# A change to a kernel

A Trainium2 kernel in raw Bass. Each change is traced through the code before it is run; then its result is given, and at the end why.

## The inputs

From the reference program:

~~~python
kernel_name = 'mk_seq_postln_d2_jaxref_r8_128fe3'
~~~

The reference program's inputs, by name, type and shape:

~~~text
L0_attn_x: float32 [16, 256, 128]
L0_attn_Wqkv: float32 [128, 384]
L0_attn_Wproj: float32 [128, 128]
L0_attn_bproj: float32 [128]
L0_attn_q_scale: float32 [8]
L0_attn_k_scale: float32 [8]
L0_ffn_gate_w: float32 [16, 128]
L0_ffn_w1: float32 [16, 128, 512]
L0_ffn_w2: float32 [16, 512, 128]
L1_attn_Wq: float32 [128, 128]
L1_attn_Wk: float32 [128, 128]
L1_attn_Wv: float32 [128, 1024]
L1_attn_Wo: float32 [1024, 128]
L1_ffn_cn_w1: float32 [128, 128]
L1_ffn_cn_b1: float32 [128]
L1_ffn_cn_w2: float32 [128, 64]
L1_ffn_cn_b2: float32 [64]
L1_ffn_cn_w3: float32 [64, 32]
L1_ffn_cn_b3: float32 [32]
L1_ffn_cn_w4: float32 [32, 1]
L1_ffn_cn_b4: float32 [1]
L1_ffn_gc_w1: float32 [128, 64]
L1_ffn_gc_b1: float32 [64]
L1_ffn_gc_w2: float32 [64, 32]
L1_ffn_gc_b2: float32 [32]
L1_ffn_gc_w3: float32 [32, 1]
L1_ffn_gc_b3: float32 [1]
L1_ffn_adaptive_range: float32 [1]
~~~

## The kernel

This version passes the check below. Parts that the changes do not touch are left out, as marked.

~~~python
from contextlib import ExitStack
import concourse.bass as bass
from concourse import mybir
FP32 = mybir.dt.float32
BF16 = mybir.dt.bfloat16
I32 = mybir.dt.int32
U32 = mybir.dt.uint32
ALU = mybir.AluOpType
ACT = mybir.ActivationFunctionType
AX = mybir.AxisListType
P = 128
B, N, C = 16, 256, 128
NB = N // P
T = B * N
# ... lines 15 to 17 left out
QUADS = H // 4
# ... lines 19 to 21 left out
E, FF = 16, 512
CAP = int(1.25 * T / E)
CAP += CAP % 2
SLOTS = E * CAP
FC = FF // P
class Steps:
    def __init__(self, eng, sem, per_batch):
        self.eng, self.sem, self.per_batch = eng, sem, per_batch
# ... lines 30 to 32 left out
    def did(self, ins):
        ins.then_inc(self.sem, 1)
        self.n += 1
    def wait(self):
        self.eng.wait_ge(self.sem, self.base + self.n)
    def end(self):
        assert self.n == self.per_batch, (self.n, self.per_batch)
# ... lines 40 to 45 left out
    for sem, value in waits:
        at_least(eng, sem, value)
def pipelined(eng, step, ahead, behind, total=B, unroll=2, first=0):
    lo, hi = max(behind, first), total - ahead
    hi -= (hi - lo) % unroll
    for b in range(-ahead, lo):
        step(b, b // unroll, b % unroll)
    with eng.Fori(0, (hi - lo) // unroll) as turn:
        for b in range(lo, lo + unroll):
            step(turn * unroll + b, turn + b // unroll, b % unroll)
    for b in range(hi, total + behind):
        step(b, b // unroll, b % unroll)
def real(b):
    return not isinstance(b, int) or 0 <= b < B
def unrolled(step, ahead, behind):
    for b in range(-ahead, B + behind):
        step(b, b // 2, b % 2)
Q_PARTS = (0, 1, 2, 0, 1, 0)
K_PARTS = (0, 0, 0, 1, 1, 2)
SLOT_LOADS = 2 * len(Q_PARTS)
RINGS = 3
P_RING = 4
X2_RING = 8
def load_slots(eng, part, parts, q_ring, k_ring, loaded, queries=True, keys=True):
    for slot, (of_q, of_k) in enumerate(zip(Q_PARTS, K_PARTS)):
        if queries and of_q == part:
            eng.dma_start(q_ring[slot:P:8, :, :], parts[:, part, 0:N]).then_inc(loaded, 16)
# ... lines 73 to 78 stand in the diff
        sem = lambda name: ctx.enter_context(nc.semaphore(name))
        self.k = k
        self.iota_base = sb("iota_base", [P, E], I32)
        self.iota_back = sb("iota_back", [P, E], I32)
        self.iota_dump = sb("iota_dump", [P, T // P], I32)
        self.gate_rows = sb("gate_rows", [E, C], FP32)
        self.ks = sb("ks_rep", [P, HD], FP32)
        self.small = sb("bound_parts", [P, 4], FP32)
        self.filled, self.cut, self.loaded = sem("filled"), sem("cut"), sem("loaded")
        self.gate_in, self.gate_turned, self.gate_set, self.made = (sem(n) for n in ("gate_in", "gate_turned", "gate_set", "const_step"))
    def loads(self, sp, gate_w, q_scale, k_scale):
        k = self.k
        sp.dma_start(self.gate_rows[:, :], gate_w).then_inc(self.gate_in, 16)
        sp.dma_start(k["qks"][:, :], q_scale[None, :].broadcast_to([P, HD])).then_inc(self.loaded, 16)
        sp.dma_start(self.ks[:, :], k_scale[None, :].broadcast_to([P, HD])).then_inc(self.loaded, 16)
    def shapes(self, pool):
        k = self.k
        pool.memset(k["ident"][:, :], 0.0).then_inc(self.filled, 1)
        pool.wait_ge(self.filled, 1)
        pool.affine_select(out=k["ident"][:, :], in_=k["ident"][:, :], compare_op=ALU.not_equal, fill=1.0,
                           base=0, pattern=[[-1, P]], channel_multiplier=1).then_inc(self.cut, 1)
        pool.memset(k["tri_bf"][:, :], 1.0).then_inc(self.filled, 1)
        pool.memset(k["corner"][:, :], 0.0).then_inc(self.filled, 1)
        pool.iota(self.iota_base[:, :], pattern=[[CAP, E]], base=0, channel_multiplier=0).then_inc(self.filled, 1)
        pool.iota(self.iota_back[:, :], pattern=[[-1, E]], base=E, channel_multiplier=0).then_inc(self.filled, 1)
        pool.iota(self.iota_dump[:, :], pattern=[[P, T // P]], base=SLOTS, channel_multiplier=1).then_inc(self.filled, 1)
        pool.wait_ge(self.filled, 6)
        pool.affine_select(out=k["tri_bf"][:, :], in_=k["tri_bf"][:, :], compare_op=ALU.is_ge, fill=0.0,
                           base=0, pattern=[[1, P]], channel_multiplier=-1).then_inc(self.cut, 1)
        pool.wait_ge(self.cut, 2)
        for half in range(2):
            rows = k["corner"][64 * half:64 * half + 64, :].rearrange("p (a b) -> p a b", b=P)
# ... lines 111 to 121 left out
    def fills(self, dve):
# ... lines 123 to 126 left out
        s.did(dve.memset(k["ones_bf"][:, :].bitcast(I32), 0x3F803F80))
        s.did(dve.memset(k["minus_half"][:, :], -0.5))
    def rest(self, dve, ps):
# ... lines 130 to 133 left out
        s.did(dve.tensor_copy(k["ident_bf"][:, :], k["ident"][:, :]))
# ... lines 135 to 152 left out
def l0_layer(nc, k, x, Wqkv, Wproj, bproj, gate_w, q_scale, k_scale, w1, w2, x1_d, disp_d):
    SC = 4 * N
    CHUNKS = QUADS * NB
# ... lines 156 to 159 left out
    VG = C + E
    def v_first(j):
        return VQ * j - VW * (j % 2)
    with ExitStack() as ctx:
        sb = lambda name, shape, dt: ctx.enter_context(nc.sbuf_tensor("l0_" + name, shape, dt))
        pb = lambda name, shape, dt: ctx.enter_context(nc.psum_tensor("l0_" + name, shape, dt))
        sem = lambda name: ctx.enter_context(nc.semaphore("l0_" + name))
        two = range(2)
        w_qkv = sb("w_qkv", [P, 3 * C], FP32)
        w_val = sb("w_val", [P, VG], FP32)
        w_proj = sb("w_proj", [P, VG], FP32)
# ... lines 171 to 198 left out
        logits = sb("logits", [P, NB, E], FP32)
        top = sb("top", [P, NB], FP32)
        below = k["x3"][:, 0:T // P * E // C, :].rearrange("p a b -> p (a b)").rearrange("p (n e) -> p n e", e=E)
        cand = sb("cand", [P, NB, E], FP32)
        first = sb("first", [P, NB], FP32)
        hot_bf = sb("hot_bf", [P, NB, E], BF16)
        slots = sb("slots", [P, NB, E], FP32)
        choices = sb("choices", [P, NB, E], FP32)
        picked = sb("picked", [P, NB], FP32)
        above = sb("above", [P, T // P], FP32)
        apart = sb("apart", [P, NB], FP32)
        moved = sb("moved", [P, NB], FP32)
        esum = sb("esum", [P, T // P], FP32)
        prob = sb("prob", [P, T // P], FP32)
        sidx = [sb(f"sidx{i}", [P, NB], U32) for i in two]
        ps_s = [pb(f"ps_s{i}", [P, SC], FP32) for i in two]
        ps_o = pb("ps_o", [P, 2 * N], FP32)
        ps_a = [pb(f"ps_a{i}", [P, 512], FP32) for i in two]
        ps_b = pb("ps_b", [P, 512], FP32)
        w_qkv_in, w_in, cleared, w_val_set = (sem(n) for n in ("w_qkv_in", "w_in", "cleared", "w_val_set"))
        v_ones, weight_step = sem("v_ones"), sem("weight_step")
        x_in, xr_in = [sem(f"x_in{i}") for i in two], [sem(f"xr_in{i}") for i in range(3)]
        xT_ps, xT_sb, qk_ps, sq_sb, v_ps, v_sb = (sem(n) for n in ("xT_ps", "xT_sb", "qk_ps", "sq_sb", "v_ps", "v_sb"))
        norm_step, qkT_ps, hi_sb = (sem(n) for n in ("norm_step", "qkT_ps", "hi_sb"))
        split_step, lo_sb = sem("split_step"), sem("lo_sb")
        stacks_in = [sem(f"stacks_in{i}") for i in range(RINGS)]
        scores_ps, probs_sb, pv_done, o_out = (sem(n) for n in ("scores_ps", "probs_sb", "pv_done", "o_out"))
# ... lines 226 to 231 stand in the diff
        x1_out, sent = [sem(f"x1_out{i}") for i in two], [sem(f"sent{i}") for i in two]
        block = ctx.enter_context(nc.Block())
        NORM, SPLIT, ATT, LN, POW, GATE, RANK = 11 + 2 * NB, 2, 2, 1 + 2 * NB + NB, 2, 6, 9
        KEYS = NORM - 2 * NB
        CONTEXT_AT = 1
        STATS = 1 + 2 * NB
        V_OUT = NB
        W_IN = 16 * (2 + 2 * 4)
        ring_full = lambda b: (b // RINGS + 1) * 16 * SLOT_LOADS
        def rows(dram, b):
            return dram[b * N:(b + 1) * N, :].rearrange("(j p) c -> p j c", p=P)
        @block.sync
        def _(sp):
            def zero_slots(first, last):
                for n in range(first, last):
                    part = disp_d[n * 5 * P:(n + 1) * 5 * P, :].rearrange("(p a) c -> p (a c)", a=5)
                    sp.dma_start(part, k["zeros"][:, :]).then_inc(disp_zero, 16)
            ZEROS = SLOTS // (5 * P)
            def expert_weights(n):
                e, second = divmod(n, 2)
                if second:
                    sp.dma_start(k["w2"][e], w2[e].rearrange("(f p) c -> p f c", p=P)).then_inc(k["w2_in"][e], 16)
                else:
                    sp.dma_start(k["w1"][e], w1[e]).then_inc(k["w1_in"][e], 16)
            sp.dma_start(xin[0][:, :, :], rows(x, 0)).then_inc(x_in[0], 16)
            sp.dma_start(w_qkv[:, :], Wqkv).then_inc(w_qkv_in, 16)
            const.loads(sp, gate_w, q_scale, k_scale)
            sp.dma_start(xin[1][:, :, :], rows(x, 1)).then_inc(x_in[1], 16)
            sp.wait_ge(const.made, 1)
            zero_slots(0, ZEROS)
            def step(b, hb, p):
                o = 1 - p
                if real(b + 4) and b + 4 >= 2:
                    sp.wait_ge(xT_ps, b + 3)
                    sp.dma_start(xin[p][:, :, :], rows(x, b + 4)).then_inc(x_in[p], 16)
                if real(b + 1):
                    if real(b - 2):
                        sp.wait_ge(ln_step, (b - 2) * LN + 1)
                    sp.dma_start(xr[(b + 1) % 3][:, :, :], rows(x, b + 1)).then_inc(xr_in[(b + 1) % 3], 16)
                if 2 <= b < 2 + 2 * len(k["w1"]):
                    expert_weights(b - 2)
                if real(b + 2):
                    i = (b + 2) % RINGS
                    if b + 2 < RINGS:
                        sp.wait_ge(cleared, 2 * RINGS)
                    else:
                        sp.wait_ge(scores_ps, (b + 3 - RINGS) * CHUNKS)
                    sp.wait_ge(hi_sb, b + 3)
                    load_slots(sp, 0, parts[p], q_ring[i], k_ring[i], stacks_in[i])
                    sp.wait_ge(split_step, (b + 3) * SPLIT)
                    load_slots(sp, 1, parts[p], q_ring[i], k_ring[i], stacks_in[i])
                    sp.wait_ge(lo_sb, b + 3)
                    load_slots(sp, 2, parts[p], q_ring[i], k_ring[i], stacks_in[i])
                if real(b - 1):
                    sp.wait_ge(ln_step, b * LN)
                    sp.dma_start(rows(x1_d, b - 1), x1[o][:, :, :]).then_inc(x1_out[o], 16)
# ... lines 288 to 296 stand in the diff
        def _(pe):
            ident, ident_bf = k["ident"], k["ident_bf"]
            def scores(b, p, c):
                j, kb = divmod(c, NB)
                i = b % RINGS
                if c == 0:
                    pe.wait_ge(stacks_in[i], ring_full(b))
                at_least(pe, probs_sb, b * CHUNKS + c - 1)
                for e in two:
                    for r in two:
                        g, half = 2 * r + e, slice(64 * r, 64 * r + 64)
                        last = pe.matmul(ps_s[c % 2][:, g * N:(g + 1) * N], k_ring[i][half, 2 * j + e, kb * P:(kb + 1) * P],
                                         q_ring[i][half, 2 * j + e, :], start=True, stop=True)
                last.then_inc(scores_ps, 1)
            def context(b, p, c):
                j, kb = divmod(c, NB)
                t, u = divmod(j, 2)
                if c == 0:
                    if b == 0:
                        pe.wait_ge(v_ones, 4)
                    at_least(pe, o_out, b)
                    pe.wait_ge(v_sb, (b + 1) * V_OUT)
                pe.wait_ge(probs_sb, b * CHUNKS + c + 1)
                for g in range(4):
                    f = v_first(j) + 32 * g
                    last = pe.matmul(ps_o[32 * g:32 * g + 32, t * N:(t + 1) * N], vpad[p][:, kb, f:f + 32],
                                     probs[c % RING][:, g * N:(g + 1) * N],
                                     start=u == 0 and kb == 0, stop=u == 1 and kb == NB - 1)
                last.then_inc(pv_done, 1)
            def values(b):
                pe.wait_ge(xT_sb, min(b + 3, B))
                at_least(pe, norm_step, min(b + 2, B) * NORM)
                for j in range(NB):
# ... lines 330 to 335 stand in the diff
                    if c < CHUNKS - 1 and real(b):
                        scores(b, p, c + 1)
                    if c == 0 and real(b + 2):
                        pe.wait_ge(xT_sb, b + 3)
                        if real(b + 1):
                            pe.wait_ge(split_step, (b + 1) * SPLIT + 1)
                        at_least(pe, v_sb, (b + 1) * V_OUT)
                        at_least(pe, of_x_in, b + 1)
                        if b == -2:
                            pe.wait_ge(w_qkv_in, 16)
                        for j in range(NB):
                            last = pe.matmul(ps_a[j][:, 0:2 * C], xT[(b + 2) % 3][:, j * P:(j + 1) * P], w_qkv[:, 0:2 * C],
                                             start=True, stop=True)
                        last.then_inc(qk_ps, 1)
                        if b == -2:
                            const.sum_gate(pe, ps_b)
                        if b == -1:
                            pe.wait_ge(w_in, W_IN)
                            pe.wait_ge(const.gate_set, 1)
                            pe.transpose(ps_b[:, 0:P], w_proj[:, 0:C], ident[:, :]).then_inc(fold_ps, 1)
                            pe.wait_ge(fold_sb, 2)
                            pe.matmul(ps_b[:, 0:E], attT[:, 0:P], k["gate_T"][:, :], start=True, stop=True)
                            pe.matmul(ps_b[:, E:2 * E], attT[:, P:2 * P], k["gate_T"][:, :], start=True, stop=True)\
                              .then_inc(fold_ps, 1)
                    if c == CONTEXT_AT and real(b - 1):
                        pe.wait_ge(o_out, b)
                        if b == 1:
                            pe.wait_ge(fold_sb, 4)
                        at_least(pe, rank_step, (b - 2) * RANK + 2)
                        for q in range(NB):
                            for t in range(2):
# ... lines 367 to 372 stand in the diff
                        context(b, p, c - 1)
                    if c == 6 and b == -1:
                        scores(0, 0, 0)
                    if c == 6 and real(b + 2):
                        pe.wait_ge(norm_step, (b + 3) * NORM)
                        for n in range(2 * NB):
                            s, j = divmod(n, NB)
                            last = pe.transpose(ps_a[0][:, n * P:(n + 1) * P], qkn[p][:, j, s * C:(s + 1) * C], ident[:, :])
                        last.then_inc(qkT_ps, 1)
                    if c == 6 and real(b + 3):
                        pe.wait_ge(x_in[o], ((b + 3) // 2 + 1) * 16)
                        if b == -3:
                            pe.wait_ge(const.cut, 1)
                        for j in range(NB):
                            last = pe.transpose(ps_a[1][:, j * P:(j + 1) * P], xin[o][:, j, :], ident[:, :])
                        last.then_inc(xT_ps, 1)
                        if b == -3:
                            const.turn_gate(pe, ps_b)
                    if c == CONTEXT_AT + 1 and real(b - 1):
                        pe.wait_ge(att_step, b * ATT)
# ... lines 393 to 419 stand in the diff
            act.wait_ge(const.made, 1)
            act.activation(probs[0][:, 0:1], k["zeros"][:, 0:1], ACT.Exp).then_inc(table_in, 1)
            for i in two:
                halves = vpad[i][:, :, :].rearrange("p j n -> p (j n)").rearrange("p (u n) -> p u n", u=2)
                act.activation(halves, k["zeros"][:, 0:halves.shape[2]].unsqueeze(1).broadcast_to([P, 2, halves.shape[2]]), ACT.Copy)\
                   .then_inc(v_ones, 1)
            act.wait_ge(v_ones, 2)
            act.wait_ge(const.made, 2)
            for i in two:
                dens = vpad[i][:, :, :].rearrange("p j (q g w) -> p (j q) g w", q=QUADS, w=VW)[:, :, 0:8:2, HD]
                act.activation(dens, k["ones"][:, 0:4 * NB * QUADS].rearrange("p (n g) -> p n g", g=4), ACT.Copy).then_inc(v_ones, 1)
            def exponentials(b, c):
                act.wait_ge(scores_ps, b * CHUNKS + c + 1)
                at_least(act, pv_done, b * CHUNKS + c + 1 - RING)
                if b == 0 and c == 0:
                    act.wait_ge(table_in, 1)
                    act.wait_ge(k["constants_set"], 1)
                act.activation(probs[c % RING][:, :], ps_s[c % 2][:, :], ACT.Exp, bias=k["minus_bound"][:, :],
                               scale=SCALE).then_inc(probs_sb, 1)
            def values_out(b):
                act.wait_ge(v_ps, b + 1)
                at_least(act, pv_done, (b - 1) * CHUNKS)
                for j in range(NB):
                    dst = vpad[b % 2][:, j, :].rearrange("p (q g w) -> p q g w", q=QUADS, w=VW)
                    act.activation(dst[:, :, 0:8:2, 0:HD],
                                   ps_a[1][:, j * VG:j * VG + C].rearrange("p (q g w) -> p q g w", q=QUADS, w=HD),
                                   ACT.Copy).then_inc(v_sb, 1)
                at_least(act, gate_step, (b - 4) * GATE + 1)
                act.activation(of_x[b % 4][:, :, :],
                               ps_a[1][:, 0:NB * VG].rearrange("p (j c) -> p j c", c=VG)[:, :, C:VG],
                               ACT.Copy).then_inc(of_x_in, 1)
            def step(b, hb, p):
                o = 1 - p
                for c in range(CHUNKS):
                    if c == 1 and real(b + 2):
# ... lines 455 to 459 left out
                        if b == -1:
# ... lines 461 to 463 left out
                            act.activation(attT[:, 0:P], ps_b[:, 0:P], ACT.Copy).then_inc(fold_sb, 1)
                            act.wait_ge(fold_ps, 2)
                            act.activation(w_proj[:, C:VG], ps_b[:, 0:E], ACT.Copy).then_inc(fold_sb, 1)
                            act.activation(gate_bias[:, :], ps_b[:, E:2 * E], ACT.Copy).then_inc(fold_sb, 1)
                    if c < CHUNKS - 1 and real(b):
                        exponentials(b, c + 1)
                    if c == 6 and b == -1:
                        exponentials(0, 0)
                    if c == 6 and real(b + 2):
                        act.wait_ge(qkT_ps, b + 3)
                        if real(b):
                            act.wait_ge(stacks_in[b % RINGS], ring_full(b))
                        act.activation(parts[p][:, 0, :], ps_a[0][:, :], ACT.Copy).then_inc(hi_sb, 1)
                    if c == 6 and real(b + 3):
                        act.wait_ge(xT_ps, b + 4)
                        at_least(act, v_ps, b + 1)
                        act.activation(xT[(b + 3) % 3][:, :], ps_a[1][:, 0:N], ACT.Copy).then_inc(xT_sb, 1)
                    if c == CONTEXT_AT + 1 and real(b - 1):
                        act.wait_ge(attT_ps, b)
                        at_least(act, proj_ps, b - 1)
                        act.activation(attT[:, :], ps_b[:, 0:N], ACT.Copy).then_inc(attT_sb, 1)
                    if c == CHUNKS - 1 and real(b + 1):
                        if b == -1:
                            act.wait_ge(v_ones, 4)
                        else:
                            exponentials(b + 1, 0)
                        values_out(b + 1)
                    if c == CHUNKS - 1 and real(b):
                        act.wait_ge(pv_done, (b + 1) * CHUNKS)
                        at_least(act, oT_ps, b)
                        act.activation(o_sb[:, :], ps_o[:, :], ACT.Copy).then_inc(o_out, 1)
# ... lines 495 to 500 stand in the diff
            for i in range(RINGS):
                dve.memset(q_ring[i][:, :, :].bitcast(FP32), 0.0).then_inc(cleared, 1)
            const.rest(dve, ps_b)
            dve.wait_ge(k["constants_set"], 1)
            dve.wait_ge(w_qkv_in, 16)
            dve.tensor_copy(w_val[:, 0:C].rearrange("p (q r w) -> p q r w", q=QUADS, r=2),
                            w_qkv[:, 2 * C:3 * C].rearrange("p (r q w) -> p q r w", q=QUADS, r=2)).then_inc(w_val_set, 1)
            before, dump = k["slots_before"], k["dump"]
            norm, split, attn = Steps(dve, norm_step, NORM), Steps(dve, split_step, SPLIT), Steps(dve, att_step, ATT)
            ln, gate, route = Steps(dve, ln_step, LN), Steps(dve, gate_step, GATE), Steps(dve, rank_step, RANK)
            over = lambda a, n: a.unsqueeze(2).broadcast_to([P, a.shape[1], n])
            each = lambda a: a.unsqueeze(1).broadcast_to([P, NB, a.shape[1]])
            def roots(b):
                s = norm
                s.wait()
                s.did(dve.tensor_scalar(nr_y[:, :].bitcast(I32), ms[:, :].bitcast(I32), -0.5, GUESS, ALU.mult, ALU.add))
                s.wait()
                s.did(dve.tensor_tensor(rms[:, :], ms[:, :], nr_y[:, :], ALU.mult))
                s.wait()
                s.did(dve.tensor_tensor(nr_t[:, :], rms[:, :], nr_y[:, :], ALU.mult))
                s.wait()
                s.did(dve.scalar_tensor_tensor(nr_y[:, :], nr_t[:, :], -3.0, nr_y[:, :], ALU.add, ALU.mult))
                s = norm
                s.wait()
                s.did(dve.tensor_tensor(rms[:, :], ms[:, :], nr_y[:, :], ALU.mult))
                s.wait()
                s.did(dve.tensor_tensor(nr_t[:, :], rms[:, :], nr_y[:, :], ALU.mult))
# ... lines 528 to 537 left out
            def normalised(b, p):
# ... lines 539 to 552 left out
                s.end()
            def all_logits(b):
                s = gate.batch(b)
                dve.wait_ge(of_x_set, b + 1)
                s.did(dve.tensor_tensor(logits[:, :, :], ps_b[:, 0:NB * VG].rearrange("p (j c) -> p j c", c=VG)[:, :, C:VG],
                                        of_x[b % 4][:, :, :], ALU.add))
            def statistics(b):
                s = ln
                s.wait()
                for j in range(NB):
                    s.did(dve.bn_stats(stats[:, j, :], y[:, j, :]))
                s.wait()
                at_least(dve, pow_step, b * POW)
                for j in range(NB):
                    s.did(dve.bn_aggr(mv[:, j, :], stats[:, j, :]))
            def gates(b):
                s = gate
                s.wait()
                s.did(dve.tensor_reduce(top[:, :], logits[:, :, :], AX.X, ALU.max))
                s.wait()
                here = below[:, b * NB:(b + 1) * NB, :]
                s.did(dve.tensor_tensor(here, logits[:, :, :], over(top[:, :], E), ALU.subtract))
                s.wait()
                s.did(dve.scalar_tensor_tensor(cand[:, :, :], here, 0.0, each(k["backwards"][:, :]), ALU.is_ge, ALU.mult))
                s.wait()
                s.did(dve.tensor_reduce(first[:, :], cand[:, :, :], AX.X, ALU.max))
                s.wait()
                at_least(dve, rank_ps, b)
                s.did(dve.tensor_tensor(hot_bf[:, :, :], cand[:, :, :], over(first[:, :], E), ALU.is_equal))
                s.end()
            def ranks(b):
                s = route.batch(b)
# ... lines 585 to 590 stand in the diff
                s = route
                cols = slice(b * NB, (b + 1) * NB)
                kept_below = float((E + 1) * CAP)
                s.did(dve.tensor_tensor(choices[:, :, :], slots[:, :, :], hot_bf[:, :, :], ALU.mult))
                s.wait()
                s.did(dve.tensor_reduce(picked[:, :], choices[:, :, :], AX.X, ALU.add))
                s.wait()
                s.did(dve.scalar_tensor_tensor(above[:, cols], first[:, :], float(CAP), picked[:, :], ALU.mult, ALU.add))
# ... lines 599 to 609 stand in the diff
                s.did(dve.tensor_tensor(below, below, over(rstd[:, :], E), ALU.mult))
                dve.wait_ge(exp_sb, 1)
                s.did(dve.tensor_reduce(esum[:, :], below, AX.X, ALU.add))
                s.wait()
                s.did(dve.reciprocal(prob[:, :], esum[:, :]))
                s.wait()
                s.did(dve.scalar_tensor_tensor(k["weight"][:, :], above[:, :], float((E + 1) * CAP), prob[:, :],
                                               ALU.is_lt, ALU.mult))
                s.end()
            def step(b, hb, p):
                o = 1 - p
                if real(b - 1):
                    s = attn.batch(b - 1)
                    dve.wait_ge(oT_ps, b)
                    ctxs = ps_b[:, :].rearrange("p (n w) -> p n w", w=VW)
                    s.did(dve.reciprocal(rden[:, :], ctxs[:, :, HD]))
                    s.wait()
                    at_least(dve, attT_ps, b - 1)
                    s.did(dve.tensor_tensor(att[:, :].rearrange("p (n w) -> p n w", w=HD), ctxs[:, :, 0:HD],
                                            over(rden[:, :], HD), ALU.mult))
                    s.end()
                if real(b + 2):
                    s = norm.batch(b + 2)
                    dve.wait_ge(sq_sb, (b + 3) * NB)
                    s.did(dve.tensor_reduce(ms[:, :], sq[:, :, :].rearrange("p j (n w) -> p (j n) w", w=HD), AX.X, ALU.add))
                    roots(b + 2)
                if real(b + 2):
                    normalised(b + 2, p)
                if b == -2:
                    const.centre_gate(dve, ps_b)
                    dve.wait_ge(const.gate_set, 1)
                    dve.tensor_copy(w_val[:, C:VG], k["gate_T"][:, :]).then_inc(w_val_set, 1)
                if real(b - 1):
# ... lines 643 to 645 left out
                    s.did(dve.tensor_tensor(y[:, :, :], ps_b[:, 0:NB * VG].rearrange("p (j c) -> p j c", c=VG)[:, :, 0:C],
# ... lines 647 to 652 left out
                if real(b + 2):
# ... lines 654 to 659 left out
                    s.end()
                if real(b - 1) and real(b):
                    statistics(b - 1)
                if real(b - 1) and real(b):
                    ranks(b - 1)
                    routes(b - 1, (b - 1) // 2, o)
                if real(b - 1):
# ... lines 667 to 669 left out
                    at_least(dve, sent[o], 16 * NB * (hb - 1 + p))
# ... lines 671 to 674 left out
                    s.end()
                if real(b - 1) and not real(b):
                    ranks(b - 1)
# ... lines 678 to 681 left out
        def _(pool):
# ... lines 683 to 691 left out
                    first_row = 64 * t + 16 * g
                    pool.dma_start(w_proj[first_row:first_row + 16, 0:C], rows_of[t, g // 2, g % 2]).then_inc(w_in, 16)
            def step(b, hb, p):
                o = 1 - p
                if real(b):
                    if b == 0:
                        pool.wait_ge(w_in, W_IN)
                        pool.wait_ge(fold_sb, 4)
                    if real(b + 2):
                        pool.wait_ge(norm_step, (b + 2) * NORM + KEYS)
                    pool.wait_ge(xr_in[b % 3], (b // 3 + 1) * 16)
                    pool.tensor_tensor(xr[b % 3][:, :, :], xr[b % 3][:, :, :],
                                       b_proj[:, :].unsqueeze(1).broadcast_to([P, NB, C]), ALU.add).then_inc(xr_step, 1)
                    pool.wait_ge(of_x_in, b + 1)
                    pool.tensor_tensor(of_x[b % 4][:, :, :], of_x[b % 4][:, :, :],
                                       gate_bias[:, :].unsqueeze(1).broadcast_to([P, NB, E]), ALU.add).then_inc(of_x_set, 1)
                if real(b + 2):
                    pool.wait_ge(split_step, (b + 3) * SPLIT)
                    pool.tensor_tensor(parts[p][:, 2, :], rest[:, :], parts[p][:, 1, :], ALU.subtract).then_inc(lo_sb, 1)
                if real(b - 1):
                    if b == 1:
                        pool.wait_ge(k["constants_set"], 1)
                    at_least(pool, ln_step, (b - 1) * LN + STATS)
                    pool.tensor_scalar(veps[:, :], mv[:, :, 1], EPS_LN, None, ALU.add).then_inc(pow_step, 1)
                    pool.wait_ge(pow_step, (b - 1) * POW + 1)
                    pool.tensor_tensor(rstd[:, (b - 1) * NB:b * NB], veps[:, :], k["minus_half"][:, 0:NB], ALU.pow).then_inc(pow_step, 1)
                if real(b - 1):
# ... lines 719 to 725 stand in the diff
            unrolled(step, 2, 1)
def second_layer_weights(sb):
    C2, C4 = C // 2, C // 4
    return {
        "w_qk_in": sb("w_qk_in", [P, 2 * C], FP32), "w_v": sb("w_v", [P, H * DV], FP32),
        "w_o": sb("w_o", [P, PAIRS, C], FP32),
        "sums": sb("sums", [P, QUADS, 32], FP32),
        "cn_w": [sb("cn_w1", [P, C], FP32), sb("cn_w2", [P, C2], FP32),
                 sb("cn_w3", [P, 2 * C4], FP32),
                 sb("cn_w4", [P, 4], FP32)],
        "cn_b": [sb(f"cn_b{i}", [P, 1], FP32) for i in (1, 2, 3, 4)],
        "gc_w": [sb("gc_w1", [P, C2], FP32), sb("gc_w2", [C2, C4], FP32), sb("gc_w3", [C4, 1], FP32)],
        "gc_b": [sb("gc_b1", [C2, 1], FP32), sb("gc_b2", [C4, 1], FP32), sb("gc_b3", [P, 1], FP32)],
        "spread": sb("spread", [P, 1], FP32),
    }
def load_second_layer(pool, k, a, cleared, loaded):
    load = lambda dst, src: pool.dma_start(dst, src).then_inc(loaded, 16)
    column, repeated = (lambda v: v.unsqueeze(1)), (lambda v: v[None, :].broadcast_to([P, 1]))
    (w1, w2, w3, w4), (b1, b2, b3, b4) = k["cn_w"], k["cn_b"]
    (g1, g2, g3), (gb1, gb2, gb3) = k["gc_w"], k["gc_b"]
    pool.memset(k["sums"][:, :, :], 0.0).then_inc(cleared, 1)
    pool.memset(w3[:, :], 0.0).then_inc(cleared, 1)
    pool.memset(w4[:, :], 0.0).then_inc(cleared, 1)
    pool.wait_ge(cleared, 3)
    for j in range(QUADS):
        pool.memset(k["sums"][:, j, j:32:QUADS], 1.0).then_inc(cleared, 1)
    load(k["w_qk_in"][:, 0:C], a["L1_attn_Wq"])
# ... lines 753 to 775 left out
def expert_tiles(dram, e, sbuf):
    full = CAP // P
    r = dram[e * CAP:(e + 1) * CAP, :] if isinstance(e, int) else dram[bass.ds(e * CAP, CAP), :]
    yield r[0:full * P, :].rearrange("(t p) c -> p t c", p=P), sbuf[:, 0:full, :]
    if CAP % P:
        yield r[full * P:CAP, :], sbuf[0:CAP % P, full, :]
def experts(nc, k, a, disp_d, eout_d):
# ... lines 783 to 786 left out
    with ExitStack() as ctx:
        sb = lambda name, shape, dt: ctx.enter_context(nc.sbuf_tensor("ex_" + name, shape, dt))
        pb = lambda name, shape, dt: ctx.enter_context(nc.psum_tensor("ex_" + name, shape, dt))
        sem = lambda name: ctx.enter_context(nc.semaphore("ex_" + name))
        two = range(2)
        xe, xe_in = k["xe"], k["xe_in"]
# ... lines 793 to 809 left out
        real = lambda e: not isinstance(e, int) or 0 <= e < E
        def expert(dram, e):
            return dram[e] if isinstance(e, int) else dram[bass.ds(e, 1)].rearrange("a b c -> (a b) c")
        LOADS = 16 * len(list(expert_tiles(disp_d, 0, xe[0])))
        def copies(he, q):
            return he * 6 + (1, 3, 4, 6)[q]
        def rows(dram, e, first, n):
            return dram[e * CAP + first:e * CAP + first + n, :] if isinstance(e, int) else dram[bass.ds(e * CAP + first, n), :]
        @block.sync
        def _(sp):
            def step(e, he, q):
# ... lines 821 to 824 left out
                if real(e + 4) and (not isinstance(e, int) or e + 4 >= 2):
                    wait_apart(sp, k, (xeT_ps, e + 3))
                    for dram, sbuf in expert_tiles(disp_d, e + 4, xe[p]):
                        sp.dma_start(sbuf, dram).then_inc(xe_in[p], 16)
# ... lines 829 to 845 left out
        def _(pe):
            def step(e, he, q):
# ... lines 848 to 860 left out
                if real(e + 2):
                    pe.wait_ge(xe_in[p], (half(2) + 1) * LOADS)
                    at_least(pe, xeT_sb, e + 2)
                    for t, n in TILES:
                        last = pe.transpose(ps_x[:, t:t + n], xe[p][0:n, t // P, :], k["ident"][0:n, 0:n])
# ... lines 866 to 885 left out
        def _(act):
# ... lines 887 to 894 left out
        def _(pool):
            load_second_layer(pool, k, a, cleared, later_in)
            for ring in k["k_ring"]:
                for row in (63, 127):
                    pool.dma_start(ring[row:row + 1, :, :], k["ones_bf"][0:H // 2 * N // P, :]).then_inc(rows_set, 16)
            pool.wait_ge(rows_set, 2 * RINGS * 16)
        @block.vector
        def _(dve):
# ... lines 903 to 917 left out
def second_layer(nc, k, rden_d, x1_d, eout_d, out):
# ... lines 919 to 927 left out
    with ExitStack() as ctx:
        sb = lambda name, shape, dt: ctx.enter_context(nc.sbuf_tensor("l1_" + name, shape, dt))
        pb = lambda name, shape, dt: ctx.enter_context(nc.psum_tensor("l1_" + name, shape, dt))
        sem = lambda name: ctx.enter_context(nc.semaphore("l1_" + name))
        two = range(2)
# ... lines 933 to 1017 left out
        at = {pair: i for i, pair in enumerate(order)}
# ... lines 1019 to 1025 left out
        def rows(dram, b):
            return dram[b * N:(b + 1) * N, :].rearrange("(j p) c -> p j c", p=P)
# ... lines 1028 to 1030 left out
        def _(sp):
# ... lines 1032 to 1088 left out
        def _(pe):
            ident, ident_bf = k["ident"], k["ident_bf"]
# ... lines 1091 to 1116 left out
            def scores_by_query(b, c):
                if real(b):
# ... lines 1119 to 1123 left out
                    for u in two:
                        r = slice(64 * u, 64 * u + 64)
                        pe.matmul(scores[0:64, u, P:3 * P], ident_bf[r, r], k["corner"][r, :],
                                  start=True, stop=False, skip_group_check=True)
                    for u in two:
                        r = slice(64 - 64 * u, 128 - 64 * u)
                        later = scores[64:128, u, P:3 * P].rearrange("p (a k) -> p a k", k=P)[:, :, 64:P]
                        pe.matmul(later, ident_bf[r, r], k["corner"][r, :].rearrange("p (a k) -> p a k", k=P)[:, :, 0:64],
# ... lines 1132 to 1141 left out
            def maxima_by_head(b, half):
                if real(b):
# ... lines 1144 to 1151 left out
                    for j, a in enumerate((2, 0)):
                        last = pe.transpose(turned[:, j * P:(j + 1) * P],
                                            neg_max[:, a, half, :, :].rearrange("p u h -> p (u h)"), ident_bf[:, :])
# ... lines 1155 to 1269 left out
            def turn(n, g):
# ... lines 1271 to 1277 left out
                at_least(pe, x3T_sb, at[n, g] - 1)
                for j in range(GB):
                    last = pe.transpose(ps_t[at[n, g] % 2][:, j * P:(j + 1) * P], src[:, s * HB + g * GB + j, :], ident[:, :])
                last.then_inc(t_ps, 1)
            def layer1(n, g):
                pe.wait_ge(x3T_sb, at[n, g] + 1)
# ... lines 1284 to 1287 left out
                at_least(pe, h1_sb, at[n, g] - 1)
                pe.matmul(ps_1[at[n, g] % 2], w1[:, :], x3T[g][:, :], start=True, stop=True).then_inc(h1_ps, 1)
            def layer2(n, i):
                pe.wait_ge(h1_sb, at[n, 2 * i + 1] + 1)
# ... lines 1292 to 1416 left out
        def _(act):
# ... lines 1418 to 1498 left out
            def gelu1(n, g):
                act.wait_ge(h1_ps, at[n, g] + 1)
                at_least(act, h2_ps, (n - 1) * 2 + g // 2 + 1)
                act.activation(h1[g][:, :], ps_1[at[n, g] % 2], ACT.Gelu, bias=b1[:, :]).then_inc(h1_sb, 1)
# ... lines 1503 to 1523 left out
            def copy_out(n, g):
                act.wait_ge(t_ps, at[n, g] + 1)
                if n > 0:
                    act.wait_ge(h1_ps, at[n - 1, g] + 1)
                if 0 < n <= HALVES:
                    act.wait_ge(summed, (n - 1) * GROUPS + g + 1)
                act.activation(x3T[g][:, :], ps_t[at[n, g] % 2], ACT.Copy).then_inc(x3T_sb, 1)
# ... lines 1531 to 1624 left out
        def _(dve):
# ... lines 1626 to 1636 left out
            def normalise(s, y, mv, rstd, pow_sem, b, out):
# ... lines 1638 to 1640 left out
                s.end()
# ... lines 1642 to 1691 left out
            def lower_parts(b):
                if real(b):
# ... lines 1694 to 1699 left out
                    s.end()
# ... lines 1701 to 1746 left out
            def token_sums(s, g):
                dve.wait_ge(x3T_sb, at[s, g] + 1)
# ... lines 1749 to 1753 left out
            def twisted_moments(s):
# ... lines 1755 to 1764 left out
                m.end()
# ... lines 1766 to 1790 left out
            def two_cycles(s):
# ... lines 1792 to 1800 left out
                c.end()
            def variances(s):
# ... lines 1803 to 1814 left out
                f.end()
# ... lines 1816 to 1906 left out
        def _(pool):
# ... lines 1908 to 1919 left out
            def gather(b):
                if real(b):
                    at_least(pool, x2_step, (b - 2) * X2 + NB)
                    for j in range(NB):
                        col = b * NB + j
                        pool.indirect_dma_start(out=eg[b % 2][:, j, :], out_offset=None, in_=eout_d,
                                                in_offset=bass.IndirectOffsetOnAxis(ap=k["fetch"][:, col:col + 1], axis=0))\
# ... lines 1927 to 2004 left out
def program(nc, a, out, debug=None):
    x = a["L0_attn_x"].rearrange("b n c -> (b n) c")
    scratch = lambda name, shape, dt: nc.dram_tensor(name, shape, dt, kind="Internal").ap()
    x1_d = scratch("x1_d", [T, C], FP32) if not debug else debug["x1"]
    disp_d = scratch("disp_d", [SLOTS + T, C], FP32)
    eout_d = scratch("eout_d", [SLOTS, C], FP32) if not debug else debug["eout"]
    rden_d = scratch("rden_d", [2, P, N], FP32)
    with ExitStack() as ctx:
        sb = lambda name, shape, dt: ctx.enter_context(nc.sbuf_tensor(name, shape, dt))
        k = {
            "ident": sb("ident", [P, P], FP32), "ident_bf": sb("ident_bf", [P, P], BF16),
            "tri_bf": sb("tri_bf", [P, P], BF16), "ones_bf": sb("ones_bf", [P, P], BF16),
            "ones": sb("ones", [P, P], FP32), "corner": sb("corner", [P, 2 * P], BF16),
# ... lines 2018 to 2023 left out
            "w1_in": [ctx.enter_context(nc.semaphore(f"hidden_in{i}")) for i in range(4)],
            "w2_in": [ctx.enter_context(nc.semaphore(f"output_in{i}")) for i in range(4)],
            "xe": [sb(f"xe{i}", [P, -(-CAP // P), C], FP32) for i in range(2)],
            "xe_in": [ctx.enter_context(nc.semaphore(f"xe_in{i}")) for i in range(2)],
            "constants_set": ctx.enter_context(nc.semaphore("constants_set")),
            "fetch": sb("fetch", [P, T // P], U32), "weight": sb("weight", [P, T // P], FP32),
# ... lines 2030 to 2037 left out
        l0_layer(nc, k, x, a["L0_attn_Wqkv"], a["L0_attn_Wproj"], a["L0_attn_bproj"],
                 a["L0_ffn_gate_w"], a["L0_attn_q_scale"], a["L0_attn_k_scale"],
                 a["L0_ffn_w1"], a["L0_ffn_w2"], x1_d, disp_d)
        experts(nc, k, a, disp_d, eout_d)
# ... lines 2042 to 2063 left out
~~~

## The check

Each version is built for the chip and then run in the instruction-level simulator with its race detector on. The run must end, and the outputs must be finite and agree with the reference within bounds. A version can fail by a data race, a semaphore race, a deadlock, NaN or inf, wrong values, a read of memory that it has not written, or a refusal by the build. The simulator fills memory that was never written with NaN and refuses most reads of bytes that still belong to an earlier tile.

## Change 1, to the kernel above

~~~diff
--- before.py
+++ after.py
@@ -73,6 +73,9 @@
         if keys and of_k == part:
             eng.dma_start(k_ring[slot:P:8, :, :], parts[:, part, N:2 * N]).then_inc(loaded, 16)
 GUESS = float(0x5F3759DF)
+def keep_awake(pe, k, bank, n):
+    for _ in range(n):
+        pe.matmul(bank[:, 0:2 * P], k["ident_bf"][:, :], k["corner"][:, :], start=True, stop=True)
 class Constants:
     def __init__(self, nc, ctx, k):
         sb = lambda name, shape, dt: ctx.enter_context(nc.sbuf_tensor(name, shape, dt))
@@ -226,6 +229,7 @@
         oT_ps, att_step, attT_ps, attT_sb, proj_ps = (sem(n) for n in ("oT_ps", "att_step", "attT_ps", "attT_sb", "proj_ps"))
         xr_step, ln_step, pow_step, of_x_in, of_x_set = (sem(n) for n in ("xr_step", "ln_step", "pow_step", "of_x_in", "of_x_set"))
         gate_step, exp_sb, rank_ps, rank_step = (sem(n) for n in ("gate_step", "exp_sb", "rank_ps", "rank_step"))
+        last_fetch = sem("last_fetch")
         fold_ps, fold_sb, table_in = sem("fold_ps"), sem("fold_sb"), sem("table_in")
         disp_zero = sem("disp_zero")
         const = Constants(nc, ctx, k)
@@ -288,9 +292,8 @@
             unrolled(step, 2, 1)
             for i in two:
                 sp.wait_ge(sent[i], 16 * NB * B // 2)
-            for e in two:
-                for dram, sbuf in expert_tiles(disp_d, e, k["xe"][e]):
-                    sp.dma_start(sbuf, dram).then_inc(k["xe_in"][e], 16)
+            for dram, sbuf in expert_tiles(disp_d, 0, k["xe"][0]):
+                sp.dma_start(sbuf, dram).then_inc(k["xe_in"][0], 16)
             for i in two:
                 sp.wait_ge(x1_out[i], 16 * B // 2)
         @block.tensor
@@ -330,6 +333,15 @@
                     last = pe.matmul(ps_a[1][:, j * VG:(j + 1) * VG], xT[b % 3][:, j * P:(j + 1) * P],
                                      w_val[:, :], start=True, stop=True)
                 last.then_inc(v_ps, 1)
+            def ranks(b):
+                pe.wait_ge(gate_step, b * GATE)
+                at = lambda n: ps_b[:, NB * VG + n * E:NB * VG + (n + 1) * E]
+                pe.matmul(at(0), k["tri_bf"][:, :], hot_bf[:, 0, :], start=True, stop=True)
+                pe.matmul(at(1), k["ones_bf"][:, :], hot_bf[:, 0, :], start=True, stop=False)
+                pe.matmul(at(1), k["tri_bf"][:, :], hot_bf[:, 1, :], start=False, stop=True)
+                pe.matmul(at(2), k["ones_bf"][:, :], hot_bf[:, 0, :], start=True, stop=False)
+                pe.matmul(at(2), k["ones_bf"][:, :], hot_bf[:, 1, :], start=False, stop=True)\
+                  .then_inc(rank_ps, 1)
             def step(b, hb, p):
                 o = 1 - p
                 for c in range(CHUNKS):
@@ -367,6 +379,8 @@
                                 last = pe.transpose(ps_b[:, (2 * q + t) * P:(2 * q + t + 1) * P],
                                                     o_sb[:, t * N + q * P:t * N + (q + 1) * P], ident[:, :])
                         last.then_inc(oT_ps, 1)
+                        if b == B:
+                            keep_awake(pe, k, ps_s[0], 11)
                     if c == CHUNKS - 1 and real(b + 1) and b != -1:
                         scores(b + 1, o, 0)
                     if c > 0 and real(b):
@@ -393,27 +407,28 @@
                         for j in range(NB):
                             last = pe.transpose(ps_b[:, j * P:(j + 1) * P], att[:, j * C:(j + 1) * C], ident[:, :])
                         last.then_inc(attT_ps, 1)
+                        if b == B:
+                            keep_awake(pe, k, ps_s[0], 4)
                     if c == CONTEXT_AT + 3 and real(b - 1):
                         pe.wait_ge(attT_sb, b)
                         for j in range(NB):
                             last = pe.matmul(ps_b[:, j * VG:(j + 1) * VG], attT[:, j * P:(j + 1) * P], w_proj[:, :],
                                              start=True, stop=True)
                         last.then_inc(proj_ps, 1)
+                        if b == B:
+                            keep_awake(pe, k, ps_s[0], 17)
                     if c == CHUNKS - 1 and real(b + 1):
                         if b == -1:
                             pe.wait_ge(w_val_set, 2)
                         values(b + 1)
+                    if c == CHUNKS - 1 and b == B - 1:
+                        ranks(b)
                     if c == CHUNKS - 1 and real(b):
                         context(b, p, CHUNKS - 1)
-                    if c == CHUNKS - 1 and real(b - 1):
-                        pe.wait_ge(gate_step, b * GATE)
-                        at = lambda n: ps_b[:, NB * VG + n * E:NB * VG + (n + 1) * E]
-                        pe.matmul(at(0), k["tri_bf"][:, :], hot_bf[:, 0, :], start=True, stop=True)
-                        pe.matmul(at(1), k["ones_bf"][:, :], hot_bf[:, 0, :], start=True, stop=False)
-                        pe.matmul(at(1), k["tri_bf"][:, :], hot_bf[:, 1, :], start=False, stop=True)
-                        pe.matmul(at(2), k["ones_bf"][:, :], hot_bf[:, 0, :], start=True, stop=False)
-                        pe.matmul(at(2), k["ones_bf"][:, :], hot_bf[:, 1, :], start=False, stop=True)\
-                          .then_inc(rank_ps, 1)
+                    if c == CHUNKS - 1 and real(b - 1) and b != B - 1:
+                        ranks(b)
+                    if c == CHUNKS - 1 and b == B:
+                        keep_awake(pe, k, ps_s[0], 58)
             unrolled(step, 3, 1)
         @block.scalar
         def _(act):
@@ -495,6 +510,10 @@
             unrolled(step, 3, 1)
             act.wait_ge(weight_step, 1)
             act.activation(below, below, ACT.Exp).then_inc(exp_sb, 1)
+            for i in two:
+                act.wait_ge(sent[i], 16 * NB * B // 2)
+            for dram, sbuf in expert_tiles(disp_d, 1, k["xe"][1]):
+                act.dma_start(sbuf, dram).then_inc(k["xe_in"][1], 16)
         @block.vector
         def _(dve):
             const.fills(dve)
@@ -585,6 +604,8 @@
                 dve.wait_ge(rank_ps, b + 1)
                 s.did(dve.tensor_tensor(slots[:, :, :], ps_b[:, NB * VG:NB * VG + 2 * E].rearrange("p (j e) -> p j e", j=NB),
                                         each(before[:, :]), ALU.add))
+                if b == B - 1:
+                    return
                 s.wait()
                 s.did(dve.tensor_tensor(before[:, :], ps_b[:, NB * VG + 2 * E:NB * VG + 3 * E], before[:, :], ALU.add))
             def routes(b, hb, p):
@@ -599,11 +620,16 @@
                 s.did(dve.tensor_tensor(apart[:, :], picked[:, :], dump[:, cols], ALU.subtract))
                 s.wait()
                 s.did(dve.scalar_tensor_tensor(moved[:, :], above[:, cols], kept_below, apart[:, :], ALU.is_lt, ALU.mult))
-                s.did(dve.scalar_tensor_tensor(k["fetch"][:, cols], above[:, cols], kept_below, picked[:, :], ALU.is_lt, ALU.mult))
+                if b < B - 1:
+                    s.did(dve.scalar_tensor_tensor(k["fetch"][:, cols], above[:, cols], kept_below, picked[:, :], ALU.is_lt, ALU.mult))
                 s.wait()
                 at_least(dve, sent[p], 16 * NB * hb)
                 s.did(dve.tensor_tensor(sidx[p][:, :], moved[:, :], dump[:, cols], ALU.add))
-                s.end()
+                if b < B - 1:
+                    s.end()
+                else:
+                    dve.scalar_tensor_tensor(k["fetch"][:, cols], above[:, cols], kept_below, picked[:, :], ALU.is_lt, ALU.mult)\
+                       .then_inc(last_fetch, 1)
             def weights():
                 s = Steps(dve, weight_step, 4).batch(0)
                 dve.wait_ge(pow_step, B * POW)
@@ -719,7 +745,7 @@
                     if b == 1:
                         pool.wait_ge(disp_zero, 16 * (SLOTS // (5 * P)))
                     pool.wait_ge(ln_step, b * LN)
-                    pool.wait_ge(rank_step, b * RANK)
+                    pool.wait_ge(rank_step, b * RANK if b < B else B * RANK - 2)
                     for j in range(NB):
                         pool.indirect_dma_start(out=disp_d, out_offset=bass.IndirectOffsetOnAxis(ap=sidx[o][:, j:j + 1], axis=0),
                                                 in_=x1[o][:, j, :], in_offset=None).then_inc(sent[o], 16)
~~~

### Trace

1. The diff, in order.
 - `keep_awake`: PE dummy matmuls of `ident_bf` × `corner` into `bank[:, 0:2*P]`, 256 fp32 columns.
 - New semaphore `last_fetch`.
 - SP tail: now loads only expert 0 into `xe[0]` (`xe_in[0]`).
 - PE: the rank matmuls become `ranks(b)`. At b = 15 they go before `context(b, p, 7)`; at other b they stay after it.
 - PE at b = 16: `keep_awake` into `ps_s[0]`, with 11, 4, 17 and 58 matmuls.
 - ACT tail: waits on both `sent`, then loads expert 1 into `xe[1]` (`xe_in[1]`).
 - DVE `ranks(b)`: for b = 15 it returns after writing `slots`, without the wait and the `before` update.
 - DVE `routes(b)`: for b = 15 the `fetch` write moves after `sidx`, increments `last_fetch`, and `s.end()` is skipped.
 - Pool: at b = 16 the `rank_step` wait becomes `B * RANK - 2`.

2. Sizes: T = 16·256 = 4096, CAP = int(1.25·4096/16) = 320, NB = 2, RANK = 9, GATE = 6. No SBUF buffer is added, and one semaphore is.

3. `keep_awake` and `ps_s[0]`. Could ACT still be reading `ps_s[0]`? The first call comes at b = 16, c = 1, after `pe.wait_ge(o_out, b)` with value 16. ACT increments `o_out` for batch 15 on the copy that follows `act.wait_ge(pv_done, (b + 1) * CHUNKS)`. `pv_done` reaches that value only after PE has waited on every `probs_sb` of batch 15, so each Exp read of `ps_s` is complete. No `scores` call comes later. 256 fp32 columns are 1 KiB, inside one bank. The operands are bf16 in SBUF and the output is fp32 PSUM, with start and stop both set: legal.

4. `ident_bf` and `corner` as sources in this layer. `ident_bf` is written by DVE in `const.rest`, before its `w_val` copy. PE waits `w_val_set` 2 at b = -1, and the DVE order with its `constants_set` wait stands between. `corner` is cut by Pool under `const`. Lines 111 to 121 and 135 to 152, which hold the final counts, are left out. By b = 16 the PE has passed many waits that follow those constants, so no failure can be shown here.

5. PE `ranks(15)` moved earlier. It waits `gate_step` 15·6 = 90, which is the end of `gates(14)` in DVE's step 15. That needs `proj_ps` of batch 14, issued by PE at c = 4 of step 15, ahead of c = 7. It does not need `context(15, 7)`. `values(b + 1)` is not called at b = 15 because `real(16)` is false. Hence no cycle is visible. `ranks(16)` still follows under `real(b - 1) and b != B - 1`, so `rank_ps` reaches 16 in all.

6. The split of the expert loads. ACT waits `sent[i]` at 16·2·16/2 = 256 for both i, the full total: 8 batches × 2 scatters × 16. SP waits the same totals for expert 0. `xe_in[1]` still receives the same increments. The page on DMA in the Trainium skill says that only a semaphore's full count means all data has landed, and 256 is the full count. HWDGE from ACT suits a plain copy. That hunk holds.

7. Counting `rank_step`. A normal batch has `slots` 1, `before` 2, `choices` 3, `picked` 4, `above` 5, `apart` 6, `moved` 7, `fetch` 8, `sidx` 9, matching RANK = 9. Batch 15 has `slots`, `choices`, `picked`, `above`, `apart`, `moved`, `sidx`: 7. The total is 15·9 + 7 = 142, and Pool waits 16·9 − 2 = 142. So the scatter waits for `sidx`. Skipping `s.end()` avoids the assertion 7 == 9. PE's `at_least(pe, rank_step, (b - 2) * RANK + 2)` at b = 16 asks for 128, in batch 14, which still has all nine.

8. Which waits left with the early return? The old `ranks` was `slots`, `s.wait()`, `before`. That `s.wait()` protects the `before` update, but it is also the only wait after the `slots` write. `routes` opens with `s = route`, `cols`, `kept_below`, then `s.did(dve.tensor_tensor(choices[...], slots[...], hot_bf[...], ALU.mult))`; no wait stands in front of it.

9. Could a hidden line stand between them? The old hunk at 585 covers lines 585 to 590: `wait_ge`, `slots` (two lines), `s.wait()`, `before`, `def routes`. Lines 591 to 598 run from `s = route` to `above`, and 599 is `apart`; the numbering leaves no gap. The calls at b = 16 are `ranks(b - 1)` at line 677 and then left-out lines 678 to 681, ending at the Pool block's decorator. They must hold the `routes` call, the `unrolled` call, and the `weights` call. That leaves no room for a wait between `ranks` and `routes`.

10. So for batch 15 DVE issues: wait `rank_ps` 16; write `slots`; read `slots` into `choices`. The first `s.wait()` comes after `choices`. Does queue order close this? The VectorE page of the Trainium skill says that the drain between VectorE instructions does not make a same-engine read-after-write safe, and that stale reads were measured with no semaphore between two consecutive ops. Here the two ops are consecutive, with the full `[P, 2, 16]` fp32 tile written and then read.

11. Does this kernel rely elsewhere on bare VectorE order for a dependent pair? In `routes`, `picked` waits for `choices`, `above` waits for `picked`, `apart` needs only `picked`, and `moved` waits again. `gates` and `roots` do the same. The waits sit exactly at true dependences, which fits a detector that demands them. The new pair is the exception.

12. The moved `fetch`: it reads `above` and `picked`, both already waited for before `sidx`. Nothing printed waits on `last_fetch`; its reader is `gather` in a later block, and the block boundary's behaviour is not printed. This is a lesser point.

13. Weighing. Counts, PSUM use and DMA splits hold. The fault is met on every schedule in batch 15: an unordered write of `slots` and read by `choices` on VectorE, because the early return drops the wait they shared. The expected result is a reported data race.

Verdict before the run: it fails with a data race (chance of passing: 6 in 100).

### Result

The version failed with a data race.

~~~text
RaceCondition: Single-core race (core 0)
READ(l0_slots) without proper synchronization with prior op WRITE(l0_slots) which is DVE instruction #667, but this READ is only synchronized with DVE instructions through #664.
Prior Instruction I-4507 : DVE TensorTensor wait:S[l0_rank_ps]>=16 out=[dt.float32@l0_slots_set:[[32, 128], [1, 32]]] in=[dt.float32@l0_ps_b_set+288:[[512, 128], [1, 32]], dt.float32@slots_before_set:[[16, 128], [0, 2], [1, 16]]] op=AluOpType.add  update:S[l0_rank_step]++1
Current Instruction I-4508 : DVE TensorTensor out=[dt.float32@l0_choices_set:[[32, 128], [1, 32]]] in=[dt.float32@l0_slots_set:[[32, 128], [1, 32]], dt.bfloat16@l0_hot_bf_set:[[32, 128], [1, 32]]] op=AluOpType.mult  update:S[l0_rank_step]++1
~~~

## Trying a fix

Steps 8 to 10 found it: WRITE(l0_slots), DVE #667 (I-4507, waiting l0_rank_ps>=16), is read by I-4508 into l0_choices, synchronized only through #664. A repair keeps `s.wait()` ahead of batch 15's `return`; the `before` update stays dropped. No other printed batch-15 pair lost its wait.

~~~diff
--- before.py
+++ after.py
@@ -605,7 +605,7 @@
                 s.did(dve.tensor_tensor(slots[:, :, :], ps_b[:, NB * VG:NB * VG + 2 * E].rearrange("p (j e) -> p j e", j=NB),
                                         each(before[:, :]), ALU.add))
+                s.wait()
                 if b == B - 1:
                     return
-                s.wait()
                 s.did(dve.tensor_tensor(before[:, :], ps_b[:, NB * VG + 2 * E:NB * VG + 3 * E], before[:, :], ALU.add))
             def routes(b, hb, p):
~~~

Batch 15 now waits for `rank_step` 136, which the `slots` write supplies, before `choices` reads. The wait adds no increment, so the total stays 142 and Pool's wait still fits; no cycle arises. The remaining risk is a hidden fault: nothing printed waits on `last_fetch`. The final write of `weight` likewise has no printed wait after it in this layer, so the block boundary likely covers both. A pass is expected. Chance of passing: 90 in 100.

The patched version passed the check.

The run confirms the reordered wait in the simulator; the patched version was not run on a chip. It cures the fault and gives up only batch 15's back-to-back issue of `slots` and `choices`. "No other printed batch-15 pair lost its wait" is false: Pool's old wait for 144 also counted the `fetch` write that `gather` reads, and 142 does not. `last_fetch` has no printed wait, and no run tested that hunk alone. The behaviour of the block boundary that the try counts on is not printed either.

## Why change 1 failed

The rule is on the VectorE page of the Trainium skill: the drain does not make a same-engine read-after-write safe, and a wait on the writer's semaphore does. Before the change, one `s.wait()` in `ranks` ordered both `before` and `choices` behind `slots`, in every batch. Stale reads were measured on trn2 between consecutive ops, so a chip is exposed to stale slots and wrong scatter and fetch rows; this exact pair was not run on one.

The trace in hindsight. The forecast before the run was right, and steps 8 to 10 decided it. Recounted: 15·9 + 7 = 142 = 16·9 − 2; 14·9 + 2 = 128; 15·6 = 90; 8·2·16 = 256. Step 9 inferred the content of left-out lines between the last `ranks(b - 1)` call and the Pool block; the result confirms that no wait stood there. Step 4 left the constants' final counts open, and step 5's chunk number 7 rests on a left-out `H`. Step 12's point, that no printed line waits on `last_fetch`, also holds in the patched version, whose pass shows no race there in the simulator.

To carry over. When an early return or a skipped last trip removes an update, check whether a wait in the skipped part also orders an earlier write before a later read outside that part, even when both run on VectorE.
